# A change to a kernel

A Trainium2 kernel in raw Bass. Each change is traced through the code before it is run; then its result is given, and at the end why.

## The inputs

From the reference program:

~~~python
kernel_name = 'mk_lm_tower_d1_tok_ids4096_r4_ade688'
~~~

The reference program's inputs, by name, type and shape:

~~~text
x: int32 [16, 512]
L0_tok_W: float32 [1024, 4100]
L0_tok_b: float32 [1024]
L0_attn_Win: float32 [128, 1024]
L0_attn_bin: float32 [128]
L0_attn_ln1_w: float32 [4, 128]
L0_attn_ln1_b: float32 [4, 128]
L0_attn_phz_re: float32 [4, 128]
L0_attn_phz_im: float32 [4, 128]
L0_attn_lc_re: float32 [4, 128]
L0_attn_lc_im: float32 [4, 128]
L0_attn_sc_lin: float32 [4, 128]
L0_attn_ln2_w: float32 [4, 128]
L0_attn_ln2_b: float32 [4, 128]
L0_attn_W1: float32 [4, 512, 128]
L0_attn_b1: float32 [4, 512]
L0_attn_W2: float32 [4, 128, 512]
L0_attn_b2: float32 [4, 128]
L0_attn_lnl_w: float32 [128]
L0_attn_lnl_b: float32 [128]
L0_attn_Wout: float32 [1024, 128]
L0_attn_bout: float32 [1024]
L0_ffn_W: float32 [1024, 1024]
L0_ffn_bias: float32 [1024]
L0_ffn_A: float32 [16, 16, 1024]
L0_ffn_Bf: float32 [16, 1024, 16]
L0_ffn_coeffs: float32 [16]
L0_ffn_scales: float32 [16]
~~~

## The kernel

This version passes the check below. Parts that the changes do not touch are left out, as marked.

~~~python
import concourse.bass as bass
from concourse import mybir
from contextlib import ExitStack
P = 128
ABSMAX = bass.bass_isa.ReduceOp.absmax
VOCAB, DIM, DFF, DEPTH = 1024, 128, 512, 4
NSEQ, SEQ = 16, 512
ORDER = 4
EXP = 16 * 16
TILES = NSEQ * SEQ // P
TPS = SEQ // P
STEPS = 2 * TPS
ROUNDS = NSEQ // 2
ROWS = ORDER * (VOCAB + 1)
EPS = 1e-5
ZUP = 256.0
WUP = 4096.0
PCOLS = {}
_at = 0
for _n, _w in (("ln1_w", 4), ("ln1_b", 4), ("phz_re", 4), ("phz_im", 4), ("lc_re", 4), ("lc_im", 4),
               ("sc_lin", 4), ("ln2_w", 4), ("ln2_b", 4), ("b2", 4), ("b1", 16), ("lnl_w", 1),
               ("lnl_b", 1), ("tok_b", 8), ("coeffs", 2), ("scales", 2)):
    PCOLS[_n] = (_at, _w)
    _at += _w
PWIDTH = _at
def program(nc, idx, tok_wt, tok_w, cols, tok_b, win, bin_, w1t, w2t, woutt, bout, ffn_wt, ffn_bias,
# ... lines 27 to 29 left out
    ALU, ACT, AX = mybir.AluOpType, mybir.ActivationFunctionType, mybir.AxisListType
    HV = VOCAB // 2
    VC = VOCAB // P
    FC = DFF // P
    KC = EXP // P
    ctx = ExitStack()
    with ctx:
        def sb(name, shape, dt=f32):
            return ctx.enter_context(nc.sbuf_tensor(name, shape, dt))
        def pb(name, shape, dt=f32):
            return ctx.enter_context(nc.psum_tensor(name, shape, dt))
        def sem(name):
            return ctx.enter_context(nc.semaphore(name))
# ... lines 43 to 50 left out
        w1h = sb("w1h", [P, DEPTH * DFF], f16)
        w1l = sb("w1l", [P, DEPTH * DFF], f16)
        w2 = sb("w2", [P, DEPTH, FC, DIM])
        woh = sb("woh", [P, VOCAB], f16)
        wol = sb("wol", [P, VOCAB], f16)
# ... lines 56 to 63 left out
        G = sb("G", [P, STEPS, VOCAB])
# ... lines 65 to 78 left out
        AR = sb("AR", [P, 3 * VOCAB])
# ... lines 80 to 82 left out
        ezT = [sb("ezT0", [P, 2, VOCAB], f16), sb("ezT1", [P, 2, VOCAB], f16)]
        oh = sb("oh", [P, HV])
        st = {n: sb("st_" + n, [P, TPS, 12]) for n in "cfle"}
        mv = {n: sb("mv_" + n, [P, TPS, 2]) for n in "cfle"}
# ... lines 87 to 90 left out
        TC = pb("TC", [P, SEQ])
        TF = pb("TF", [P, SEQ])
        F1 = [pb("F1a", [P, SEQ]), pb("F1b", [P, SEQ])]
        FO = pb("FO", [P, VOCAB])
        FW = pb("FW", [P, VOCAB])
        wblk = [[H1[:, 4 * b + 2 * n:4 * b + 2 * n + 2, :].rearrange("p a b -> p (a b)").rearrange("p (v j) -> p v j", v=4)
                 for n in range(2)] for b in range(2)]
        ptT = [fg[:, n, :] for n in range(2)]
        pt_rows = [fz[:, :].rearrange("p (t d) -> p t d", t=4), fy[:, :].rearrange("p (t d) -> p t d", t=4)]
        win_sb = conv[:, 4:6, :].rearrange("p a b -> p (a b)")
        winT = ezT[0][:, :, :].rearrange("p a b -> p (a b)").bitcast(f32).rearrange("p (v d) -> p v d", v=VC)
        w1f = w2[:, :, :, :].rearrange("p a b c -> p (a b c)")
        bh, wof, bfs = G[:, 5, 0:HV].bitcast(bf16), G[:, 6, :], G[:, 7, :]
        la = AR[:, 0:2 * VOCAB].rearrange("p (k i) -> p k i", k=KC)
        lb = [AR[:, 2 * VOCAB:3 * VOCAB], ezT[1][:, :, :].rearrange("p a b -> p (a b)").bitcast(f32)]
        wsum = [ezT[0][:, :, :].rearrange("p a b -> p (a b)").bitcast(f32), H1[:, STEPS - 1, :]]
        tmp = [conv[:, 2 * n:2 * n + 2, :].rearrange("p a b -> p (a b)").rearrange("p (l m) -> p l m", l=DEPTH) for n in range(2)]
        lnlb = lzf[:, :]
        weff = we[:, :, :, :].rearrange("p v h o -> p (v h o)").bitcast(f32).rearrange("p (v o) -> p v o", v=VC)
        def S(n, w=DEPTH):
            return sm[:, n:n + w]
        mag2, mag, rad, inv, cs1, sn1, t1, t2, t3, u0r, u0i = (S(4 * n) for n in range(11))
        cm, sm_ = S(44), S(48)
        wmax, wsc, wds = S(52, 3), S(56, 3), S(60, 3)
        bp4, lw = S(64, 1), S(66, 2)
        wmaxp = S(70, 3)
        stw, mvw = S(74, 12), S(86, 2)
        t4 = S(88)
        dmax, dmaxp, wpart = S(92, 3), S(96, 3), S(100, 4)
        bmask, smask = S(104, 3), S(108, 3)
        sparts = S(112, 4)
        def pcol(name, n=0, w=1):
            return par[:, PCOLS[name][0] + n:PCOLS[name][0] + n + w]
        s_par, s_idx, s_rows, s_win, s_w1, s_wo, s_w2, s_weff, s_lora, s_bo = (
            sem(n) for n in ("par_in", "idx_in", "rows_in", "win_in", "w1_in", "wo_in", "w2_in",
                             "ffnw_in", "lora_in", "bout_in"))
        s_wblk = [[sem("wblk_in%d%d" % (b, n)) for n in range(2)] for b in range(2)]
        s_tb, s_bf = sem("tok_b_in"), sem("ffn_bias_in")
        s_const = sem("consts")
        s_idx2 = sem("idx_offset")
        s_dv = sem("dve_setup")
        s_lo_chain = sem("vector_setup_chain")
        s_pl = sem("pool_setup")
        s_rad = sem("radius")
        s_pmag = sem("magnitude")
        s_winc, s_winp, s_winT, s_bpp, s_bp = (sem(n) for n in (
            "win_centred", "win_transposed", "win_t_copied", "bp_product", "bp_done"))
        s_ptp, s_pte, s_ptt, s_ptr = (sem(n) for n in (
            "ptab_product", "ptab_evacuated", "ptab_turned", "ptab_rows"))
        s_ptd = [sem("ptab_out0"), sem("ptab_out1")]
        s_ptl = sem("ptab_out_last")
        s_b1m, s_bom, s_lom = sem("b1_product"), sem("bo_product"), sem("lora_product")
        s_lbs, s_lad, s_max, s_red = sem("lora_b_weighted"), sem("lora_added"), sem("wmax_part"), sem("wmax_all")
        s_hi, s_lo, s_whi, s_wlo = sem("w_hi"), sem("w_lo"), sem("dense_hi"), sem("dense_lo")
        s_fill = sem("g_filled")
        s_scaled = sem("w_scale")
        s_setup = sem("vector_ready")
        s_gT, s_gP = sem("g_token_sum"), sem("g_projected_sum")
        s_ix, s_mv = sem("idx_now_ready"), sem("h1_moved")
        i_st, i_mv, i_ve, i_rs, i_h = (sem("in_" + n) for n in ("stats", "meanvar", "vareps", "rstd", "h"))
        c_st, c_mv, c_ve, c_rs, c_z, c_zT, c_x, c_rot, c_scan, c_prod, c_y, c_yT, c_h = (sem("conv_" + n) for n in (
            "stats", "meanvar", "vareps", "rstd", "z", "zT", "x", "rot", "scan", "prod", "y", "yT", "h"))
        f_st, f_mv, f_ve, f_rs, f_z, f_zT, f_zh, f_zl, f_f1, f_g, f_f2, f_y, f_yT, f_h = (sem("ffn_" + n) for n in (
            "stats", "meanvar", "vareps", "rstd", "z", "zT", "zh", "zl", "f1", "g", "f2", "y", "yT", "h"))
        l_st, l_mv, l_ve, l_rs, l_z, l_zT, l_zh, l_zl = (sem("last_" + n) for n in (
            "stats", "meanvar", "vareps", "rstd", "z", "zT", "zh", "zl"))
        e_wo, e_h2, e_st, e_mv, e_ve, e_rs, e_z, e_zh, e_zl, e_T, e_mm, e_out = (sem("end_" + n) for n in (
            "wo", "h2", "stats", "meanvar", "vareps", "rstd", "z", "zh", "zl", "turned", "mm", "out"))
        s_out = [sem("out_dma0"), sem("out_dma1")]
        s_out_b = sem("out_dma_second_half")
        def after(eng, s, v):
            if not (isinstance(v, int) and v <= 0):
                eng.wait_ge(s, v)
        def held(eng, v):
            return v if isinstance(v, int) else eng.to_reg(v)
        class Round:
            def __init__(self, p):
                n = p if isinstance(p, int) else 3
                self.p = p
                self.layers = n < ROUNDS
                self.first, self.n = n == 0, n
            def lora(self, k):
                return 2 * (k - 3) if self.first and 3 <= k < 3 + VC // 2 else None
            def ffn(self, k):
                return 0 <= STEPS * self.n + k - 1 < STEPS * ROUNDS
            def end(self, k):
                return self.n >= 1 and k < STEPS
            def end_mm(self, k):
                return 0 <= STEPS * (self.n - 1) + k - 1 < TILES
            def end_late(self, k):
                return 0 <= STEPS * (self.n - 1) + k - 2 < TILES
            def gather(self, k):
                return STEPS <= STEPS * self.n + 7 + k < TILES
            def stats(self, k):
                return STEPS <= STEPS * self.n + 6 + k < TILES
            def stats_at(self, k):
                return [n for n in ((0, 1), (), *((m,) for m in range(2, STEPS)))[k] if self.stats(n)] if k < STEPS else []
            def last(self, k):
                return k < 2 and self.n >= 1
            def steps(self):
                return STEPS + 2 if self.n == ROUNDS else STEPS
        def rounds(eng, body):
            body(Round(0))
            body(Round(1))
            with eng.Fori(2, ROUNDS - 1) as p:
                body(Round(p))
            body(Round(ROUNDS - 1))
            body(Round(ROUNDS))
        block = ctx.enter_context(nc.Block())
        @block.sync
        def _(sp):
            tokv = tok_w.rearrange("(v p) j -> p v j", p=P)
            def block_in(b):
                n = 512 if b < 8 else ROWS - 8 * 512
                for half in range(2):
                    if b >= 2:
                        sp.wait_ge(s_ptp, 2 * (b - 2) + half + 1)
                    sp.dma_start(wblk[b % 2][half][:, :, 0:n], tokv[:, 4 * half:4 * half + 4, 512 * b:512 * b + n]).then_inc(s_wblk[b % 2][half], 16)
            def rows_out(b):
                sp.wait_ge(s_ptr, b + 1)
                sp.dma_start(ptab[bass.ds(512 * b, 512), :].rearrange("(t p) d -> p t d", p=P), pt_rows[b % 2]).then_inc(s_ptd[b % 2], 16)
# ... lines 212 to 216 left out
            sp.dma_start(bin_row[:, :], bin_.partition_broadcast(P)).then_inc(s_rows, 16)
            sp.dma_start(bfs, ffn_bias.partition_broadcast(P)).then_inc(s_bf, 16)
            sp.dma_start(w1f, w1t).then_inc(s_w1, 16)
            block_in(1)
            sp.dma_start(wof, woutt).then_inc(s_wo, 16)
            sp.dma_start(bo_row[:, :], bout.partition_broadcast(P)).then_inc(s_bo, 16)
            for b in range(9):
                if b + 2 < 9:
                    block_in(b + 2)
                if b >= 1:
                    rows_out(b - 1)
            sp.wait_ge(s_ptr, 9)
            sp.dma_start(ptab[8 * 512:ROWS, :], pt_rows[0][0:ROWS - 8 * 512, 0, :]).then_inc(s_ptl, 16)
            sp.wait_ge(s_lo, 1)
            sp.dma_start(w2[:, :, :, :], w2t).then_inc(s_w2, 16)
            sp.dma_start(la, lora_a).then_inc(s_lora, 16)
            for q in range(KC):
                sp.dma_start(lb[q], lora_bt[:, q, :]).then_inc(s_lora, 16)
            sp.dma_start(weff[:, :, :], ffn_wt).then_inc(s_weff, 16)
            def body(r):
                for k in range(r.steps()):
                    if r.end_late(k):
                        tau = STEPS * (r.p - 1) + k - 2
                        sp.wait_ge(e_out, 2 * tau + 2)
                        sp.dma_start(out[bass.ds(tau * P, P), HV:VOCAB], oh[:, :]).then_inc(s_out_b, 16)
                    if r.end_mm(k):
                        tau = STEPS * (r.p - 1) + k - 1
                        sp.wait_ge(e_out, 2 * tau + 1)
                        sp.dma_start(out[bass.ds(tau * P, P), 0:HV], h2[(k - 1) % 2][:, 0:HV]).then_inc(s_out[(k - 1) % 2], 16)
            rounds(sp, body)
            sp.wait_ge(s_out[0], 16 * TILES // 2)
# ... lines 248 to 251 left out
            sp.wait_ge(s_ptl, 16)
        @block.gpsimd
        def _(pool):
            nc.gpsimd.memset(ident[:, :], 0.0).then_inc(s_pl, 1)
            nc.gpsimd.memset(eps_t[:, :], EPS)
            nc.gpsimd.memset(mhalf[:, :], -0.5).then_inc(s_const, 1)
            pool.wait_ge(s_pl, 1)
            nc.gpsimd.affine_select(out=ident[:, :], in_=ident[:, :], compare_op=ALU.not_equal, fill=1.0, base=0,
                                    pattern=[[-1, P]], channel_multiplier=1).then_inc(s_const, 1)
            def gather_tok(slot, ix, k):
                nc.gpsimd.indirect_dma_start(G[:, slot, :], None, tok_wt, bass.IndirectOffsetOnAxis(ap=ix[:, k:k + 1].bitcast(u32), axis=0),
                                             compute_op=ALU.add).then_inc(s_gT, 16)
            def gather_proj(slot, ix, first, rows=ROWS):
                nc.gpsimd.indirect_dma_start(pacc[:, slot, :], None, ptab[0:rows, :], bass.IndirectOffsetOnAxis(ap=ix.bitcast(u32), axis=0),
                                             compute_op=ALU.bypass if first else ALU.add).then_inc(s_gP, 16)
            nc.gpsimd.memset(t4, 0.5).then_inc(s_pl, 1)
            pool.wait_ge(s_pl, 2)
            pool.wait_ge(s_dv, 1)
            nc.gpsimd.tensor_tensor(mag, mag2, t4, ALU.pow).then_inc(s_pmag, 1)
            pool.wait_ge(s_idx2, 4)
            nc.gpsimd.tensor_copy(idx_first[:, :, :], idx_sb[:, 0:STEPS, :]).then_inc(s_pl, 1)
            pool.wait_ge(s_pl, 3)
            def first_tokens(s, k):
                if k == 0:
                    pool.wait_ge(s_fill, TPS * (s + 1))
                after(pool, s_gT, 16 * TPS * (ORDER * s + k))
                for t in range(TPS * s, TPS * s + TPS):
                    gather_tok(t, idx_first[:, t, :], k)
            def first_projected(s, k):
                last = ((k + 1) * (VOCAB + 1) - 1) // 512
                pool.wait_ge(s_ptd[0], 16 * min(last // 2 + 1, 4))
                pool.wait_ge(s_ptd[1], 16 * min((last + 1) // 2, 4))
                if last == 8:
                    pool.wait_ge(s_ptl, 16)
                after(pool, s_gP, 16 * (STEPS * k + TPS * s))
                for t in range(TPS * s, TPS * s + TPS):
                    gather_proj(t, idx_first[:, t, k:k + 1], k == 0, (k + 1) * (VOCAB + 1))
            for k in range(ORDER):
                first_tokens(0, k)
            for n in range(2):
                pool.wait_ge(s_max, n + 1)
                nc.gpsimd.partition_all_reduce(wmax[:, n + 1:n + 2], wmaxp[:, n + 1:n + 2], P, ABSMAX).then_inc(s_red, 1)
            def rstd(n, tiles, mvsem, vesem, rssem, v, at=0):
                q = slice(at, at + tiles)
                pool.wait_ge(mvsem, v + 1)
                nc.gpsimd.tensor_tensor(ve[n][:, q], mv[n][:, q, 1], eps_t[:, 0:tiles], ALU.add).then_inc(vesem, 1)
                pool.wait_ge(vesem, v + 1)
                nc.gpsimd.tensor_tensor(rs[n][:, q], ve[n][:, q], mhalf[:, 0:tiles], ALU.pow).then_inc(rssem, 1)
            for k in range(ORDER - 1):
                for s in range(2):
                    first_projected(s, k)
                first_tokens(1, k)
            for t in range(TPS):
                rstd("i", 1, i_mv, i_ve, i_rs, t, t)
            for s in range(2):
                first_projected(s, ORDER - 1)
            def body(r):
                p = r.p
                for k in range(STEPS):
                    def gather_round(kk):
                        if not r.gather(k):
                            return
                        tau, slot = STEPS * p + 7 + k, (7 + k) % STEPS
                        before = held(pool, 64 * tau + 16 * kk)
                        if kk > 0:
                            pool.wait_ge(s_const, 2)
                        pool.wait_ge(s_gT, before)
                        pool.wait_ge(s_gP, before)
                        if kk == 0:
                            nc.gpsimd.tensor_copy(idx_now[:, :], idx_sb[:, bass.ds(tau, 1), :].rearrange("p a b -> p (a b)")).then_inc(s_ix, 1)
                            filled, used = held(pool, tau + 1), held(pool, 2 * (p if k else p - 1) + slot // TPS + 1)
                            copied = held(pool, tau - STEPS + 1)
                            pool.wait_ge(s_const, 2)
                            pool.wait_ge(s_ix, copied)
                            pool.wait_ge(s_fill, filled)
                            pool.wait_ge(i_h, used)
                        gather_tok(slot, idx_now[:, :], kk)
                        gather_proj(slot, idx_now[:, kk:kk + 1], kk == 0)
                    if k == 0:
                        gather_round(0)
                    if r.first and k == 1:
                        for t in range(TPS, STEPS):
                            rstd("i", 1, i_mv, i_ve, i_rs, t, t)
                    if r.layers:
                        rstd("c", TPS, c_mv, c_ve, c_rs, STEPS * p + k)
                    if r.ffn(k):
                        rstd("f", TPS, f_mv, f_ve, f_rs, STEPS * p + k - 1)
                    if r.last(k):
                        rstd("l", TPS, l_mv, l_ve, l_rs, 2 * (p - 1) + k)
                    if k > 0:
                        gather_round(0)
                    if r.layers:
                        u, L = STEPS * p + k, k // 2
                        pool.wait_ge(c_x, u + 1)
                        after(pool, c_y, u)
                        nc.gpsimd.tensor_tensor(cxc, cx, cosT[:, L, :], ALU.mult).then_inc(c_rot, 1)
                        nc.gpsimd.tensor_tensor(cxs, cx, sinT[:, L, :], ALU.mult).then_inc(c_rot, 1)
                    gather_round(1)
                    if k == 0:
                        gather_round(2)
                    if r.end(k):
                        rstd("e", 1, e_mv, e_ve, e_rs, STEPS * (p - 1) + k)
                    if k > 0:
                        gather_round(2)
                    gather_round(3)
                    if r.first and k == 0:
                        first_tokens(1, ORDER - 1)
                    if r.first and k == 2:
                        pool.wait_ge(s_max, 3)
                        nc.gpsimd.partition_all_reduce(dmax, dmaxp, P, ABSMAX).then_inc(s_red, 1)
                    for n in r.stats_at(k):
                        rstd("i", 1, i_mv, i_ve, i_rs, STEPS * p + 6 + n, (6 + n) % STEPS)
            rounds(pool, body)
        @block.scalar
        def _(act):
            act.wait_ge(s_winp, 1)
            nc.scalar.activation(winT.rearrange("p v d -> p (v d)"), FO[:, :], ACT.Copy).then_inc(s_winT, 1)
            act.wait_ge(s_pmag, 1)
            nc.scalar.activation(rad, mag, ACT.Tanh).then_inc(s_rad, 1)
            def fill(slot):
                nc.scalar.activation(G[:, slot, :], tokb_row[:, :], ACT.Copy).then_inc(s_fill, 1)
            act.wait_ge(s_tb, 16)
            for t in range(TPS):
                fill(t)
            def high(dst, src, n):
                nc.scalar.activation(dst, src, ACT.Identity, scale=wsc[:, n:n + 1]).then_inc(s_hi, 1)
            def rows_copied(b):
                act.wait_ge(s_ptt, b + 1)
                if b >= 2:
                    act.wait_ge(s_ptd[b % 2], 16 * (b // 2))
                w = ROWS - 8 * 512
                if b < 8:
                    nc.scalar.activation(pt_rows[b % 2].rearrange("p t d -> p (t d)"), (TC, TF)[b % 2][:, :], ACT.Copy).then_inc(s_ptr, 1)
                else:
                    nc.scalar.activation(pt_rows[0][0:w, 0, :], TC[0:w, 0:P], ACT.Copy).then_inc(s_ptr, 1)
            act.wait_ge(s_bp, 1)
            for b in range(9):
                n = 512 if b < 8 else ROWS - 8 * 512
                act.wait_ge(s_ptp, 2 * b + 2)
                if b >= 2:
                    act.wait_ge(s_ptt, b - 1)
                nc.scalar.activation(ptT[b % 2][:, 0:n], F1[b % 2][:, 0:n], ACT.Identity, bias=bp4).then_inc(s_pte, 1)
                if b >= 1:
                    rows_copied(b - 1)
                if b == 3:
                    act.wait_ge(s_scaled, 1)
                    high(w1h[:, :], w1f, 1)
                    act.wait_ge(s_scaled, 2)
                    high(woh[:, :], wof, 2)
                if b == 4:
                    act.wait_ge(s_setup, 1)
                    for t in range(TPS, STEPS):
                        fill(t)
            rows_copied(8)
            def dense_high(v):
                act.wait_ge(s_lad, v + 1)
                act.wait_ge(s_scaled, 3)
                nc.scalar.activation(we[:, v, 0, :], wsum[v % 2], ACT.Identity, scale=wsc[:, 0:1]).then_inc(s_whi, 1)
            def body(r):
                p = r.p
                for k in range(STEPS):
                    u, uf, tau, L, Lf = STEPS * p + k, STEPS * p + k - 1, STEPS * (p - 1) + k, k // 2, (k - 1) % STEPS // 2
                    if r.layers:
                        act.wait_ge(c_zT, u + 1)
                        after(act, c_yT, u)
                        nc.scalar.activation(cx, TC[:, :], ACT.Silu, bias=pcol("ln1_b", L), scale=pcol("ln1_w", L)).then_inc(c_x, 1)
                    if r.ffn(k):
                        act.wait_ge(f_zT, uf + 1)
                        after(act, f_f1, 4 * uf)
                        nc.scalar.activation(fzh[:, :], TF[:, :], ACT.Copy, scale=ZUP).then_inc(f_zh, 1)
                    if k > 0 and r.lora(k - 1) is not None:
                        dense_high(r.lora(k - 1) + 1)
                    if r.last(k):
                        act.wait_ge(l_zT, 2 * (p - 1) + k + 1)
                        if r.n >= 2:
                            act.wait_ge(e_wo, STEPS * (p - 2) + TPS * (k + 1))
                        nc.scalar.activation(lzh[k][:, :], TC[:, :], ACT.Copy, scale=ZUP).then_inc(l_zh, 1)
                    if r.ffn(k):
                        for c in range(FC):
                            act.wait_ge(f_f1, 4 * uf + c + 1)
                            after(act, f_f2, uf)
                            nc.scalar.activation(fg[:, c, :], F1[c % 2][:, :], ACT.Silu, bias=b1p[:, FC * Lf + c:FC * Lf + c + 1],
                                                 scale=wds[:, 1:2]).then_inc(f_g, 1)
                    def end_high():
                        act.wait_ge(e_T, tau + 1)
                        after(act, e_mm, 2 * tau - 2)
                        nc.scalar.activation(ezT[k % 2][:, 0, :], FW[:, :], ACT.Copy, scale=ZUP).then_inc(e_zh, 1)
                    if r.end(k) and k > 0:
                        end_high()
                    if r.ffn(k):
                        act.wait_ge(f_f2, uf + 1)
                        after(act, f_yT, uf)
                        if r.last(k):
                            act.wait_ge(l_zT, 2 * (p - 1) + k + 1)
                        nc.scalar.activation(fy[:, :], TF[:, :], ACT.Identity, bias=pcol("b2", Lf)).then_inc(f_y, 1)
                    if r.end(k) and k == 0:
                        end_high()
                    if r.lora(k) is not None:
                        dense_high(r.lora(k))
                    if r.n < ROUNDS - 1:
                        act.wait_ge(s_mv, u + 1)
                        fill(k)
            rounds(act, body)
        @block.tensor
        def _(pe):
            mm = nc.tensor.matmul
            def turn(dst, src, n):
                for t in range(n):
                    last = nc.tensor.transpose(dst[:, P * t:P * t + P], src[:, P * t:P * t + P], ident[:, :])
                return last
# ... lines 462 to 470 left out
            def bias_products():
                pe.wait_ge(s_w1, 16)
                for L in range(DEPTH):
                    for c in range(FC):
                        n = FC * L + c
                        last = mm(FO[:, n:n + 1], w1f[:, P * n:P * n + P], pcol("ln2_b", L), start=True, stop=True)
                last.then_inc(s_b1m, 1)
                pe.wait_ge(s_wo, 16)
                pe.wait_ge(s_dv, 3)
                for n in range(2):
                    last = mm(FW[:, n * HV:n * HV + HV], lnlb, wof[:, n * HV:n * HV + HV], start=True, stop=True)
                last.then_inc(s_bom, 1)
            def turn_block(b):
                pe.wait_ge(s_pte, b + 1)
                if b >= 2:
                    pe.wait_ge(s_ptr, b - 1)
                dst = (TC, TF)[b % 2]
                if b < 8:
                    turn(dst, ptT[b % 2], 4).then_inc(s_ptt, 1)
                else:
                    w = ROWS - 8 * 512
                    nc.tensor.transpose(dst[0:w, 0:P], ptT[b % 2][:, 0:w], ident[:, :]).then_inc(s_ptt, 1)
# ... lines 493 to 496 left out
                for half in range(2):
                    pe.wait_ge(s_wblk[b % 2][half], 16 * (b // 2 + 1))
                    for v in range(4):
                        last = mm(F1[b % 2][:, 0:n], winT[:, 4 * half + v, :], wblk[b % 2][half][:, v, 0:n],
                                  start=half == 0 and v == 0, stop=half == 1 and v == 3)
                    last.then_inc(s_ptp, 1)
                if b >= 1:
                    turn_block(b - 1)
                if b == 1:
                    bias_products()
            turn_block(8)
            pe.wait_ge(s_ptr, 9)
            pe.wait_ge(s_lo, 2)
            def split3(dst, wh, wl, ah, al, start, stop):
                mm(dst, wh, ah, start=start, stop=False)
                mm(dst, wl, ah, start=False, stop=False)
                return mm(dst, wh, al, start=False, stop=stop)
            def lora(v):
                pe.wait_ge(s_lora, 16 * (1 + KC))
                pe.wait_ge(s_lbs, 1)
                after(pe, s_lad, v)
                for n in range(2):
                    for q in range(KC):
                        last = mm(FO[:, n * HV:n * HV + HV], la[:, q, P * v:P * v + P], lb[q][:, n * HV:n * HV + HV],
                                  start=q == 0, stop=q == KC - 1)
                last.then_inc(s_lom, 1)
            def body(r):
                p = r.p
                for k in range(STEPS + 1 if r.n == ROUNDS else STEPS):
                    u, uf, tau, Lf = STEPS * p + k, STEPS * p + k - 1, STEPS * (p - 1) + k, (k - 1) % STEPS // 2
                    def project():
                        s, t = k // TPS, k % TPS
                        pe.wait_ge(l_zl, 2 * (p - 1) + s + 1)
                        after(pe, e_zh, tau)
                        after(pe, e_zl, tau)
                        for n in range(2):
                            o = slice(n * HV, n * HV + HV)
                            mm(FW[:, o], lzh[s][:, P * t:P * t + P], woh[:, o], start=True, stop=False)
                            mm(FW[:, o], lzh[s][:, P * t:P * t + P], wol[:, o], start=False, stop=False)
                            last = mm(FW[:, o], lzl[s][:, P * t:P * t + P], woh[:, o], start=False, stop=True)
                        last.then_inc(e_wo, 1)
                    def z_conv():
                        pe.wait_ge(c_z, u + 1)
                        after(pe, c_h, u)
                        turn(TC, cz, TPS).then_inc(c_zT, 1)
                    def z_ffn():
                        pe.wait_ge(f_z, uf + 1)
                        after(pe, f_h, uf)
                        turn(TF, fz, TPS).then_inc(f_zT, 1)
                    def z_last():
                        v = 2 * (p - 1) + k
                        pe.wait_ge(l_z, v + 1)
                        if r.layers:
                            pe.wait_ge(c_x, u + 1)
                        elif k == 1:
                            pe.wait_ge(l_zl, v)
                        else:
                            pe.wait_ge(c_h, u)
                        turn(TC, fy, TPS).then_inc(l_zT, 1)
# ... lines 556 to 574 left out
                    def up(c):
                        after(pe, f_g, 4 * uf + c - 1)
                        w = slice(DFF * Lf + P * c, DFF * Lf + P * c + P)
                        split3(F1[c % 2][:, :], w1h[:, w], w1l[:, w], fzh[:, :], fzl[:, :], True, True).then_inc(f_f1, 1)
                    def z_end():
                        pe.wait_ge(e_z, tau + 1)
                        turn(FW, ez, VC).then_inc(e_T, 1)
                    def down(c):
                        pe.wait_ge(f_g, 4 * uf + c + 1)
                        return mm(TF[:, :], w2[:, Lf, c, :], fg[:, c, :], start=c == 0, stop=c == FC - 1)
# ... lines 585 to 599 left out
                    if r.first and k == 1:
                        pe.wait_ge(s_w2, 16)
                    if r.ffn(k):
                        pe.wait_ge(f_zl, uf + 1)
# ... lines 604 to 641 left out
        def _(dve):
            V = nc.vector
            done = [0]
            def chain(ins):
                done[0] += 1
                ins.then_inc(s_lo_chain, 1)
                dve.wait_ge(s_lo_chain, done[0])
# ... lines 649 to 655 left out
            chain(V.bn_aggr(mvw, stw))
            V.tensor_scalar(win_sb, win_sb, mvw[:, 0:1], None, ALU.subtract).then_inc(s_winc, 1)
            dve.wait_ge(s_idx, 16)
            for k in range(ORDER):
# ... lines 660 to 670 left out
            for q in range(3):
                chain(V.tensor_copy(bh, bfs))
                if q == 0:
                    chain(V.tensor_scalar(bias_parts[:, :], bh, bmask[:, 0:1], None, ALU.mult))
                else:
                    chain(V.scalar_tensor_tensor(out=bias_parts[:, :], in0=bh, scalar=bmask[:, q:q + 1], in1=bias_parts[:, :],
                                                 op0=ALU.mult, op1=ALU.add))
                if q < 2:
                    chain(V.tensor_tensor(bfs, bfs, bh, ALU.subtract))
            dve.wait_ge(s_b1m, 1)
            chain(V.tensor_tensor(b1p[:, :], FO[:, 0:DEPTH * FC], pcol("b1", 0, DEPTH * FC), ALU.add))
            for L in range(DEPTH):
                chain(V.tensor_scalar(w1f[:, DFF * L:DFF * L + DFF], w1f[:, DFF * L:DFF * L + DFF], pcol("ln2_w", L), None, ALU.mult))
            V.tensor_reduce(wmaxp[:, 1:2], w1f, AX.X, ALU.max, apply_absolute_value=True).then_inc(s_max, 1)
            dve.wait_ge(s_bom, 1)
            dve.wait_ge(s_bo, 16)
            chain(V.tensor_tensor(bo_row[:, :], bo_row[:, :], FW[:, :], ALU.add))
            chain(V.tensor_scalar(wof, wof, pcol("lnl_w"), None, ALU.mult))
            V.tensor_reduce(wmaxp[:, 2:3], wof, AX.X, ALU.max, apply_absolute_value=True).then_inc(s_max, 1)
            def scale(n):
                if n > 0:
                    dve.wait_ge(s_red, n)
                chain(V.tensor_scalar(wmax[:, n:n + 1], wmax[:, n:n + 1], 1e-30, None, ALU.max))
                chain(V.tensor_scalar(wds[:, n:n + 1], wmax[:, n:n + 1], 1.0 / (WUP * ZUP), None, ALU.mult))
                chain(V.reciprocal(wsc[:, n:n + 1], wmax[:, n:n + 1]))
                chain(V.tensor_scalar(wsc[:, n:n + 1], wsc[:, n:n + 1], WUP, None, ALU.mult))
                V.nop().then_inc(s_scaled, 1)
            for n in (1, 2):
                scale(n)
            dve.wait_ge(s_hi, 1)
            V.scalar_tensor_tensor(out=w1l[:, :], in0=w1f, scalar=wsc[:, 1:2], in1=w1h[:, :], op0=ALU.mult, op1=ALU.subtract).then_inc(s_lo, 1)
            dve.wait_ge(s_hi, 2)
            chain(V.scalar_tensor_tensor(out=wol[:, :], in0=wof, scalar=wsc[:, 2:3], in1=woh[:, :], op0=ALU.mult, op1=ALU.subtract))
            V.nop().then_inc(s_setup, 1)
            chain(V.tensor_tensor(lw, pcol("coeffs", 0, 2), pcol("scales", 0, 2), ALU.mult))
            dve.wait_ge(s_pmag, 1)
            chain(V.tensor_scalar(inv, mag, 1e-30, None, ALU.max))
            chain(V.reciprocal(t3, inv))
            chain(V.tensor_scalar(inv, mag, 0.0, None, ALU.is_equal))
            chain(V.tensor_tensor(t1, pcol("phz_re", 0, 4), t3, ALU.mult))
            chain(V.tensor_tensor(cs1, t1, inv, ALU.add))
            chain(V.tensor_tensor(sn1, pcol("phz_im", 0, 4), t3, ALU.mult))
            chain(V.tensor_tensor(t1, cs1, cs1, ALU.mult))
            chain(V.tensor_tensor(t2, sn1, sn1, ALU.mult))
            chain(V.tensor_tensor(t3, t1, t2, ALU.add))
            chain(V.tensor_scalar(t3, t3, -0.5, 1.5, ALU.mult, ALU.add))
# ... lines 717 to 719 left out
            chain(V.tensor_tensor(t2, sm_, pcol("lc_im", 0, 4), ALU.mult))
            chain(V.tensor_tensor(u0r, t1, t2, ALU.subtract))
            chain(V.tensor_tensor(t1, sm_, pcol("lc_re", 0, 4), ALU.mult))
            chain(V.tensor_tensor(t2, cm, pcol("lc_im", 0, 4), ALU.mult))
# ... lines 724 to 728 left out
            while m < SEQ:
# ... lines 730 to 733 left out
                chain(V.tensor_tensor(tmp[1][:, :, 0:m], S0, s4, ALU.mult))
                chain(V.tensor_tensor(cosT[:, :, m:2 * m], tmp[0][:, :, 0:m], tmp[1][:, :, 0:m], ALU.subtract))
                chain(V.tensor_tensor(tmp[0][:, :, 0:m], S0, c4, ALU.mult))
                chain(V.tensor_tensor(tmp[1][:, :, 0:m], C0, s4, ALU.mult))
                chain(V.tensor_tensor(sinT[:, :, m:2 * m], tmp[0][:, :, 0:m], tmp[1][:, :, 0:m], ALU.add))
                chain(V.tensor_tensor(t1, cm, cm, ALU.mult))
                chain(V.tensor_tensor(t2, sm_, sm_, ALU.mult))
                chain(V.tensor_tensor(t3, cm, sm_, ALU.mult))
                chain(V.tensor_tensor(cs1, t1, t2, ALU.subtract))
                chain(V.tensor_tensor(sn1, t1, t2, ALU.add))
                chain(V.tensor_scalar(sn1, sn1, -1.0, 2.0, ALU.mult, ALU.add))
                chain(V.tensor_tensor(cm, cs1, sn1, ALU.mult))
                chain(V.tensor_scalar(t3, t3, 2.0, None, ALU.mult))
                chain(V.tensor_tensor(sm_, t3, sn1, ALU.mult))
                m *= 2
            V.nop().then_inc(s_lo, 1)
            dve.wait_ge(s_rad, 1)
            dve.wait_ge(s_rows, 16)
            def norm_stats(n, src, tiles, width, s_stat, s_mean, v):
                parts = max(1, width // 512)
                for t in range(tiles):
                    for q in range(parts):
                        w = width // parts
                        last = V.bn_stats(st[n][:, t, 6 * q:6 * q + 6], src(t)[:, q * w:q * w + w])
                last.then_inc(s_stat, 1)
                done_v = held(dve, v + 1)
                dve.wait_ge(s_const, 2)
                dve.wait_ge(s_stat, done_v)
                for t in range(tiles):
                    last = V.bn_aggr(mv[n][:, t, :], st[n][:, t, 0:6 * parts])
                last.then_inc(s_mean, 1)
            def normalise(n, dst, hs):
                for t in range(TPS):
                    last = V.tensor_scalar(dst[:, P * t:P * t + P], hs(t), mv[n][:, t, 0:1], rs[n][:, t:t + 1],
                                           ALU.subtract, ALU.mult)
                return last
            def tile_stats(slot, tau):
                whole = STEPS * ORDER * 16
                dve.wait_ge(s_gT, whole // 2 if isinstance(tau, int) and tau < TPS else
                            whole if isinstance(tau, int) and tau < STEPS else 64 * tau + 64)
                for q in range(2):
                    last = V.bn_stats(st["i"][:, slot, 6 * q:6 * q + 6], G[:, slot, q * HV:q * HV + HV])
                last.then_inc(i_st, 1)
                done_v = held(dve, tau + 1)
                dve.wait_ge(s_const, 2)
                dve.wait_ge(i_st, done_v)
                V.bn_aggr(mv["i"][:, slot, :], st["i"][:, slot, :]).then_inc(i_mv, 1)
            for t in range(TPS):
                tile_stats(t, t)
            for b in range(2):
                dve.wait_ge(s_ptd[b], 64)
            dve.wait_ge(s_ptl, 16)
            def body(r):
                p = r.p
                for k in range(r.steps()):
                    u, uf, tau, L, Lf = STEPS * p + k, STEPS * p + k - 1, STEPS * (p - 1) + k, k // 2, (k - 1) % STEPS // 2
                    layers, ffn, end = r.layers, r.ffn(k), r.end(k)
                    hc, hf = h[k % 2], h[(k - 1) % 2]
                    flat = lambda a: a[:, :, :].rearrange("p t d -> p (t d)")
                    if r.first and k == 1:
                        for t in range(TPS, STEPS):
                            tile_stats(t, t)
# ... lines 796 to 829 left out
                    def low_halves(f, l):
                        if f and ffn:
                            dve.wait_ge(f_zh, uf + 1)
                            after(dve, f_f1, 4 * uf)
                            V.scalar_tensor_tensor(out=fzl[:, :], in0=TF[:, :], scalar=ZUP, in1=fzh[:, :],
                                                   op0=ALU.mult, op1=ALU.subtract).then_inc(f_zl, 1)
                        if l and r.last(k):
                            dve.wait_ge(l_zh, 2 * (p - 1) + k + 1)
                            V.scalar_tensor_tensor(out=lzl[k][:, :], in0=TC[:, :], scalar=ZUP, in1=lzh[k][:, :],
                                                   op0=ALU.mult, op1=ALU.subtract).then_inc(l_zl, 1)
                    if r.end_late(k):
                        te = tau - 2
# ... lines 842 to 845 left out
                    def end_sum():
                        dve.wait_ge(e_wo, tau + 1)
                        if not (r.n == 1 and k < 2):
                            dve.wait_ge(s_out[k % 2], 16 * ((STEPS // 2) * (p - 1) + k // 2))
                            dve.wait_ge(e_out, 2 * tau - 2)
                        dve.wait_ge(s_mv, tau + 1)
                        V.scalar_tensor_tensor(out=h2[k % 2], in0=FW[:, :], scalar=wds[:, 2:3], in1=H1[:, k, :],
                                               op0=ALU.mult, op1=ALU.add).then_inc(e_h2, 1)
                        dve.wait_ge(e_h2, tau + 1)
                        norm_stats("e", lambda t: h2[k % 2], 1, VOCAB, e_st, e_mv, tau)
                    def end_z():
                        dve.wait_ge(e_rs, tau + 1)
                        after(dve, e_T, tau)
                        V.tensor_scalar(ez, h2[k % 2], mv["e"][:, 0, 0:1], rs["e"][:, 0:1], ALU.subtract, ALU.mult).then_inc(e_z, 1)
                    def end_low():
                        dve.wait_ge(e_zh, tau + 1)
                        V.scalar_tensor_tensor(out=ezT[k % 2][:, 1, :], in0=FW[:, :], scalar=ZUP, in1=ezT[k % 2][:, 0, :],
                                               op0=ALU.mult, op1=ALU.subtract).then_inc(e_zl, 1)
                    def move():
                        if r.first and k == STEPS - 1:
                            dve.wait_ge(s_wlo, VC)
                        V.tensor_tensor(H1[:, k, :], G[:, k, :], bo_row[:, :], ALU.add).then_inc(s_mv, 1)
                    def scans():
                        rb = rad[:, L:L + 1].to_broadcast([P, SEQ])
                        for n, (src, dst, u0) in enumerate(((cxc, cur, u0r), (cxs, cui, u0i))):
                            dve.wait_ge(c_rot, 2 * u + n + 1)
                            V.tensor_tensor_scan(dst, rb, src, u0[:, L:L + 1], ALU.mult, ALU.add).then_inc(c_scan, 1)
                    def back():
                        for n, (src, dst, tab) in enumerate(((cur, cxc, cosT), (cui, cxs, sinT))):
                            dve.wait_ge(c_scan, 2 * u + n + 1)
                            V.scalar_tensor_tensor(out=dst, in0=src, scalar=pcol("sc_lin", L), in1=tab[:, L, :],
                                                   op0=ALU.mult, op1=ALU.mult).then_inc(c_prod, 1)
                        dve.wait_ge(c_prod, 2 * u + 2)
                        V.tensor_tensor(cy, cxc, cxs, ALU.add).then_inc(c_y, 1)
                    def lora_sum(v):
                        dve.wait_ge(s_weff, 16)
                        dve.wait_ge(s_lom, v + 1)
                        after(dve, s_wlo, v - 1)
                        V.tensor_tensor(wsum[v % 2], weff[:, v, :], FO[:, :], ALU.add).then_inc(s_lad, 1)
                    def lora_low(v):
                        dve.wait_ge(s_whi, v + 1)
                        V.scalar_tensor_tensor(out=we[:, v, 1, :], in0=wsum[v % 2], scalar=wsc[:, 0:1], in1=we[:, v, 0, :],
                                               op0=ALU.mult, op1=ALU.subtract).then_inc(s_wlo, 1)
                    def largest():
                        if k == 0:
                            dve.wait_ge(s_lora, 16 * (1 + KC))
                            for q in range(KC):
                                chain(V.tensor_scalar(lb[q], lb[q], lw[:, q:q + 1], None, ALU.mult))
                            V.nop().then_inc(s_lbs, 1)
                            chain(V.tensor_reduce(dmaxp[:, 1:2], la, AX.XY, ALU.max, apply_absolute_value=True))
                            for q in range(KC):
# ... lines 897 to 902 left out
                        if k == 2:
                            V.tensor_reduce(dmaxp[:, 0:1], wpart, AX.X, ALU.max, apply_absolute_value=True).then_inc(s_max, 1)
                    def dense_scale():
                        dve.wait_ge(s_red, 3)
                        chain(V.tensor_tensor(t1[:, 0:1], dmax[:, 1:2], dmax[:, 2:3], ALU.mult))
                        chain(V.scalar_tensor_tensor(out=wmax[:, 0:1], in0=t1[:, 0:1], scalar=float(EXP), in1=dmax[:, 0:1], op0=ALU.mult, op1=ALU.add))
# ... lines 909 to 921 left out
                    def out_half():
                        tp = tau - 1
                        dve.wait_ge(e_mm, 2 * tp + 1)
                        hb = h2[(k - 1) % 2][:, 0:HV]
                        V.scalar_tensor_tensor(out=hb, in0=FO[:, 0:HV], scalar=wds[:, 0:1], in1=hb, op0=ALU.mult, op1=ALU.add).then_inc(e_out, 1)
                    def conv_sum():
                        dve.wait_ge(c_yT, u + 1)
                        V.tensor_tensor(flat(hc), flat(hc), TC[:, :], ALU.add).then_inc(c_h, 1)
                    def ffn_sum():
                        dve.wait_ge(f_yT, uf + 1)
                        V.tensor_tensor(fy[:, :] if Lf == DEPTH - 1 else flat(hf), flat(hf), TF[:, :], ALU.add).then_inc(f_h, 1)
# ... lines 933 to 988 left out
def kernel(x, L0_tok_W, L0_tok_b, L0_attn_Win, L0_attn_bin, L0_attn_ln1_w, L0_attn_ln1_b, L0_attn_phz_re,
# ... lines 990 to 1022 left out
    args = [nc.dram_tensor(n, v.shape, mybir.dt.from_np(v.dtype), kind="ExternalInput").ap() for n, v in arrays.items()]
    out = nc.dram_tensor("out", (NSEQ * SEQ, VOCAB), mybir.dt.float32, kind="ExternalOutput").ap()
    ptab = nc.dram_tensor("ptab", (ROWS, DIM), mybir.dt.float32, kind="Internal").ap()
# ... lines 1026 to 1029 left out
~~~

## The check

Each version is built for the chip and then run in the instruction-level simulator with its race detector on. The run must end, and the outputs must be finite and agree with the reference within bounds. A version can fail by a data race, a semaphore race, a deadlock, NaN or inf, wrong values, a read of memory that it has not written, or a refusal by the build. The simulator fills memory that was never written with NaN and refuses most reads of bytes that still belong to an earlier tile.

## Change 1, to the kernel above

~~~diff
--- before.py
+++ after.py
@@ -100,13 +100,13 @@
         win_sb = conv[:, 4:6, :].rearrange("p a b -> p (a b)")
         winT = ezT[0][:, :, :].rearrange("p a b -> p (a b)").bitcast(f32).rearrange("p (v d) -> p v d", v=VC)
         w1f = w2[:, :, :, :].rearrange("p a b c -> p (a b c)")
-        bh, wof, bfs = G[:, 5, 0:HV].bitcast(bf16), G[:, 6, :], G[:, 7, :]
         la = AR[:, 0:2 * VOCAB].rearrange("p (k i) -> p k i", k=KC)
         lb = [AR[:, 2 * VOCAB:3 * VOCAB], ezT[1][:, :, :].rearrange("p a b -> p (a b)").bitcast(f32)]
         wsum = [ezT[0][:, :, :].rearrange("p a b -> p (a b)").bitcast(f32), H1[:, STEPS - 1, :]]
         tmp = [conv[:, 2 * n:2 * n + 2, :].rearrange("p a b -> p (a b)").rearrange("p (l m) -> p l m", l=DEPTH) for n in range(2)]
         lnlb = lzf[:, :]
         weff = we[:, :, :, :].rearrange("p v h o -> p (v h o)").bitcast(f32).rearrange("p (v o) -> p v o", v=VC)
+        wof, bfs, bh = weff[:, 0, :], weff[:, 1, :], weff[:, 2, 0:HV].bitcast(bf16)
         def S(n, w=DEPTH):
             return sm[:, n:n + w]
         mag2, mag, rad, inv, cs1, sn1, t1, t2, t3, u0r, u0i = (S(4 * n) for n in range(11))
@@ -144,7 +144,6 @@
         s_hi, s_lo, s_whi, s_wlo = sem("w_hi"), sem("w_lo"), sem("dense_hi"), sem("dense_lo")
         s_fill = sem("g_filled")
         s_scaled = sem("w_scale")
-        s_setup = sem("vector_ready")
         s_gT, s_gP = sem("g_token_sum"), sem("g_projected_sum")
         s_ix, s_mv = sem("idx_now_ready"), sem("h1_moved")
         i_st, i_mv, i_ve, i_rs, i_h = (sem("in_" + n) for n in ("stats", "meanvar", "vareps", "rstd", "h"))
@@ -227,11 +226,12 @@
                     rows_out(b - 1)
             sp.wait_ge(s_ptr, 9)
             sp.dma_start(ptab[8 * 512:ROWS, :], pt_rows[0][0:ROWS - 8 * 512, 0, :]).then_inc(s_ptl, 16)
-            sp.wait_ge(s_lo, 1)
-            sp.dma_start(w2[:, :, :, :], w2t).then_inc(s_w2, 16)
             sp.dma_start(la, lora_a).then_inc(s_lora, 16)
             for q in range(KC):
                 sp.dma_start(lb[q], lora_bt[:, q, :]).then_inc(s_lora, 16)
+            sp.wait_ge(s_lo, 1)
+            sp.dma_start(w2[:, :, :, :], w2t).then_inc(s_w2, 16)
+            sp.wait_ge(s_lo, 2)
             sp.dma_start(weff[:, :, :], ffn_wt).then_inc(s_weff, 16)
             def body(r):
                 for k in range(r.steps()):
@@ -286,25 +286,31 @@
                 after(pool, s_gP, 16 * (STEPS * k + TPS * s))
                 for t in range(TPS * s, TPS * s + TPS):
                     gather_proj(t, idx_first[:, t, k:k + 1], k == 0, (k + 1) * (VOCAB + 1))
-            for k in range(ORDER):
-                first_tokens(0, k)
-            for n in range(2):
-                pool.wait_ge(s_max, n + 1)
-                nc.gpsimd.partition_all_reduce(wmax[:, n + 1:n + 2], wmaxp[:, n + 1:n + 2], P, ABSMAX).then_inc(s_red, 1)
             def rstd(n, tiles, mvsem, vesem, rssem, v, at=0):
                 q = slice(at, at + tiles)
                 pool.wait_ge(mvsem, v + 1)
                 nc.gpsimd.tensor_tensor(ve[n][:, q], mv[n][:, q, 1], eps_t[:, 0:tiles], ALU.add).then_inc(vesem, 1)
                 pool.wait_ge(vesem, v + 1)
                 nc.gpsimd.tensor_tensor(rs[n][:, q], ve[n][:, q], mhalf[:, 0:tiles], ALU.pow).then_inc(rssem, 1)
-            for k in range(ORDER - 1):
+            def first_projected_both(k):
                 for s in range(2):
                     first_projected(s, k)
-                first_tokens(1, k)
+            first_tokens(0, 0)
+            first_tokens(0, 1)
+            first_projected_both(0)
+            first_tokens(0, 2)
+            for n in range(2):
+                pool.wait_ge(s_max, n + 1)
+                nc.gpsimd.partition_all_reduce(wmax[:, n + 1:n + 2], wmaxp[:, n + 1:n + 2], P, ABSMAX).then_inc(s_red, 1)
+            first_projected_both(1)
+            first_tokens(0, 3)
+            first_projected_both(2)
             for t in range(TPS):
                 rstd("i", 1, i_mv, i_ve, i_rs, t, t)
-            for s in range(2):
-                first_projected(s, ORDER - 1)
+            first_tokens(1, 0)
+            first_projected(0, ORDER - 1)
+            first_tokens(1, 1)
+            first_projected(1, ORDER - 1)
             def body(r):
                 p = r.p
                 for k in range(STEPS):
@@ -355,7 +361,8 @@
                         gather_round(2)
                     gather_round(3)
                     if r.first and k == 0:
-                        first_tokens(1, ORDER - 1)
+                        first_tokens(1, 2)
+                        first_tokens(1, 3)
                     if r.first and k == 2:
                         pool.wait_ge(s_max, 3)
                         nc.gpsimd.partition_all_reduce(dmax, dmaxp, P, ABSMAX).then_inc(s_red, 1)
@@ -371,7 +378,7 @@
             def fill(slot):
                 nc.scalar.activation(G[:, slot, :], tokb_row[:, :], ACT.Copy).then_inc(s_fill, 1)
             act.wait_ge(s_tb, 16)
-            for t in range(TPS):
+            for t in range(STEPS):
                 fill(t)
             def high(dst, src, n):
                 nc.scalar.activation(dst, src, ACT.Identity, scale=wsc[:, n:n + 1]).then_inc(s_hi, 1)
@@ -393,16 +400,11 @@
                 nc.scalar.activation(ptT[b % 2][:, 0:n], F1[b % 2][:, 0:n], ACT.Identity, bias=bp4).then_inc(s_pte, 1)
                 if b >= 1:
                     rows_copied(b - 1)
-                if b == 3:
-                    act.wait_ge(s_scaled, 1)
-                    high(w1h[:, :], w1f, 1)
-                    act.wait_ge(s_scaled, 2)
-                    high(woh[:, :], wof, 2)
-                if b == 4:
-                    act.wait_ge(s_setup, 1)
-                    for t in range(TPS, STEPS):
-                        fill(t)
             rows_copied(8)
+            act.wait_ge(s_scaled, 1)
+            high(w1h[:, :], w1f, 1)
+            act.wait_ge(s_scaled, 2)
+            high(woh[:, :], wof, 2)
             def dense_high(v):
                 act.wait_ge(s_lad, v + 1)
                 act.wait_ge(s_scaled, 3)
@@ -695,13 +697,6 @@
                 chain(V.reciprocal(wsc[:, n:n + 1], wmax[:, n:n + 1]))
                 chain(V.tensor_scalar(wsc[:, n:n + 1], wsc[:, n:n + 1], WUP, None, ALU.mult))
                 V.nop().then_inc(s_scaled, 1)
-            for n in (1, 2):
-                scale(n)
-            dve.wait_ge(s_hi, 1)
-            V.scalar_tensor_tensor(out=w1l[:, :], in0=w1f, scalar=wsc[:, 1:2], in1=w1h[:, :], op0=ALU.mult, op1=ALU.subtract).then_inc(s_lo, 1)
-            dve.wait_ge(s_hi, 2)
-            chain(V.scalar_tensor_tensor(out=wol[:, :], in0=wof, scalar=wsc[:, 2:3], in1=woh[:, :], op0=ALU.mult, op1=ALU.subtract))
-            V.nop().then_inc(s_setup, 1)
             chain(V.tensor_tensor(lw, pcol("coeffs", 0, 2), pcol("scales", 0, 2), ALU.mult))
             dve.wait_ge(s_pmag, 1)
             chain(V.tensor_scalar(inv, mag, 1e-30, None, ALU.max))
@@ -746,7 +741,6 @@
                 chain(V.tensor_scalar(t3, t3, 2.0, None, ALU.mult))
                 chain(V.tensor_tensor(sm_, t3, sn1, ALU.mult))
                 m *= 2
-            V.nop().then_inc(s_lo, 1)
             dve.wait_ge(s_rad, 1)
             dve.wait_ge(s_rows, 16)
             def norm_stats(n, src, tiles, width, s_stat, s_mean, v):
@@ -780,6 +774,12 @@
                 V.bn_aggr(mv["i"][:, slot, :], st["i"][:, slot, :]).then_inc(i_mv, 1)
             for t in range(TPS):
                 tile_stats(t, t)
+            for n in (1, 2):
+                scale(n)
+            dve.wait_ge(s_hi, 1)
+            V.scalar_tensor_tensor(out=w1l[:, :], in0=w1f, scalar=wsc[:, 1:2], in1=w1h[:, :], op0=ALU.mult, op1=ALU.subtract).then_inc(s_lo, 1)
+            dve.wait_ge(s_hi, 2)
+            V.scalar_tensor_tensor(out=wol[:, :], in0=wof, scalar=wsc[:, 2:3], in1=woh[:, :], op0=ALU.mult, op1=ALU.subtract).then_inc(s_lo, 1)
             for b in range(2):
                 dve.wait_ge(s_ptd[b], 64)
             dve.wait_ge(s_ptl, 16)
~~~

### Trace

1. The hunks in order:
   - Views: `wof`, `bfs` and `bh` leave `G[:, 6]`, `G[:, 7]`, `G[:, 5]` for `weff[:, 0]`, `weff[:, 1]`, `weff[:, 2, 0:HV]`, which are bytes of `we`.
   - `s_setup` is deleted.
   - SP: the `la` and `lb` loads go ahead of the `s_lo` wait. The `weff` load gains `sp.wait_ge(s_lo, 2)`.
   - Pool: first-round token gathers, projected gathers, the two all-reduces and `rstd("i")` are interleaved in a new order.
   - Pool body: `first_tokens(1, 2)` joins `first_tokens(1, 3)` at round 0, k = 0.
   - ACT: all eight `fill` calls come first. Both `high` calls move after `rows_copied(8)`.
   - DVE: `scale(1)`, `scale(2)`, `w1l` and `wol` move behind the tables and `tile_stats(0..3)`. The second `s_lo` increment is now on `wol` instead of a `nop`.

2. The new views. `weff` is `we` as f32 [P, 8, 1024], so slices 0 and 1 hold 1024 floats each. 512 floats of slice 2 give 1024 bf16, the shape `bh` had. `weff` is bound on the line before, so the names resolve. No tensor grows. Starts are multiples of 4 KiB, so operand alignment holds.

3. Can the `ffn_wt` load overwrite `wof`, `bfs` or `bh` while still in use? Accesses to `wof`: SP DMA (`s_wo`), PE in `bias_products` (`s_bom`, awaited by DVE), the chained DVE scaling, the DVE reduce, ACT `high(woh[:, :], wof, 2)` (`s_hi` 2, awaited by DVE), and finally the `wol` instruction. That instruction does `.then_inc(s_lo, 1)`, and SP waits for `s_lo` 2 before `sp.dma_start(weff[:, :, :], ffn_wt)`. Apart from SP's load of `bfs` (`s_bf`, awaited by DVE), `bfs` and `bh` are used only in chained DVE instructions earlier. All are finished at `s_lo` 2. The first write to `we` as f16 is `dense_high`, behind `s_lad`, which is behind `s_weff` 16. That closes it.

4. Does `s_lo` have ambiguous increments? There are two, `w1l` then `wol`, both on DVE, with `dve.wait_ge(s_hi, 2)` between. The Trainium skill's PSUM page says VectorE's queue is strict FIFO. Value 1 means `w1l` done, value 2 means both. At value 1 the `w2t` load overwrites `w1f`: its readers are PE (`s_b1m`), the earlier DVE scalings and reduce, ACT `high` (`s_hi` 1) and `w1l` itself, all done. PE waits `s_lo` 2 before the body, so `w1h`, `w1l`, `woh` and `wol` are all in place. `wol` is no longer chained, but the printed DVE code does not read or rewrite it later.

5. Early `la` and `lb` loads: who holds `AR` and `ezT[1]` then? They go out after `s_ptr` 9. That value follows PE's `bias_products`, which waits `s_dv` 3, so DVE work up to the increment that brings `s_dv` to 3 is covered. Printed DVE setup lines after it touch, among others, `w1f`, `wof`, `bo_row`, `sm` scratch, `conv`, `cosT` and `sinT`, and neither `AR` nor `ezT[1]`. `winT` is `ezT[0]`, not `ezT[1]`, so PE's block products do not meet `lb[1]`. Other views of `AR`, if any, are in left-out lines (near the allocation); no guess is made. Printed lines show no conflict.

6. Fills. ACT now writes `G[:, 4..7]` early. The former hazard was `bh`, `bfs` and `wof` in slots 5 to 7, and those have left. `s_fill` reaches 8 by ACT order. `first_tokens(0, 0)` waits 4 and `first_tokens(1, 0)` waits 8. Body fills start at 9 exactly as before, behind `s_mv`. Closed by `pool.wait_ge(s_fill, TPS * (s + 1))`.

7. Gather counts on Pool. `first_tokens(s, k)` waits 64·(4s + k) on `s_gT`: issue order (0,0), (0,1), (0,2), (0,3), (1,0), (1,1), then (1,2), (1,3) gives 0, 64, 128, 192, 256, 320, 384, 448. It rises by one batch each time, so each accumulate follows a completed one, as the DMA page requires. `first_projected` waits 16·(8k + 4s): (0,0), (1,0), (0,1), (1,1), (0,2), (1,2), (0,3), (1,3) gives 0, 64, 128, 192, 256, 320, 384, 448. Also right. `tile_stats(0..3)` waits `s_gT` 256, the full count of the slot 0..3 batches. Nothing of (1,0) can be counted into it, because (1,0) itself waits 256.

8. Rows of `ptab` read before they land? k = 0: last = 2, `s_ptd[0]` 32 and `s_ptd[1]` 16, blocks 0 to 2, rows below 1536; the gather sees rows below 1025. k = 1: last = 4, 48 and 32, blocks 0 to 4 for 2050 rows. k = 2: last = 6, 64 and 48, blocks 0 to 6 for 3075 rows. k = 3: 64, 64 and `s_ptl`. Two stores on one `s_ptd` do not overlap, as `rows_copied` waits for the former store before refilling `pt_rows`.

9. Deadlock, setup part. Pool after (0,1) waits for table stores. Those need SP, PE and ACT in the block loop; ACT's loop has lost its waits on `s_scaled` and `s_setup`, so it no longer needs Pool's all-reduces. PE's `bias_products` at b = 1 needs `s_w1`, `s_wo` and `s_dv` 3. DVE then reaches `s_max` 1 and 2 without waiting on a gather in any printed line. Pool's all-reduces follow, setting `s_red` 1 and 2.

10. Deadlock, late setup. DVE: tables, `s_rad` (early on ACT), `tile_stats` at `s_gT` 256. Pool reaches (0,3) after the reduces and `first_projected_both(1)`, which needs only stores. Then DVE gives `i_mv` 1..4, and Pool's `rstd` proceeds. DVE `scale(1)` finds `s_red` 1 already set. ACT ends its loop: `rows_copied(8)` needs `s_ptt` 9, issued by PE before it waits `s_lo`. ACT then does `high` on `s_scaled` 1 and 2, DVE writes `w1l` and `wol`, and PE and SP pass `s_lo` 2. No cycle.

11. Round 0. DVE at k = 1 runs `tile_stats(4..7)` with `s_gT` 512. Pool issues (1,2) and (1,3) at the end of k = 0, whose waits are on DVE and ACT work of k = 0. `dve.wait_ge(s_gT, ...)` at 512 comes only in k = 1, and Pool's `rstd` for tiles 4..7 comes at its own k = 1. Part of DVE's body is left out, but the last batch already stood at this place; only one more batch precedes it.

12. Scratch after the DVE move. `scale` uses `wmax`, `wds`, `wsc` at columns 52 to 62. The table code uses columns 0 to 51 in its printed lines. `wmax` is written by Pool before `s_red`. The nop on `s_scaled` follows a chain wait. `s_setup` has no printed user left.

13. Weighing: no fault found. The riskiest new access is `ffn_wt` landing on `weff` over `wof`, closed by `sp.wait_ge(s_lo, 2)`. The next riskiest is the early `la` load into `AR`, where allocation lines are left out. The forecast is a pass.

Verdict before the run: it passes the check (chance of passing: 86 in 100).

### Result

The version passed the check.

## Why change 1 passed

A near version failed with a semaphore race:

~~~text
SemaphoreRace: SP (I-115) waits for semaphore $143 w_lo >= 1, which can be met by DVE (I-8311) (incremented it to 1) and also by DVE (I-8314) (incremented it to 3): on hardware the wait may pass after either.
~~~

From that version to this one:

~~~diff
--- before.py
+++ after.py
@@ -509,5 +509,5 @@
             turn_block(8)
             pe.wait_ge(s_ptr, 9)
-            pe.wait_ge(s_lo, 3)
+            pe.wait_ge(s_lo, 2)
             def split3(dst, wh, wl, ah, al, start, stop):
                 mm(dst, wh, ah, start=start, stop=False)
@@ -781,5 +781,4 @@
             dve.wait_ge(s_hi, 2)
             V.scalar_tensor_tensor(out=wol[:, :], in0=wof, scalar=wsc[:, 2:3], in1=woh[:, :], op0=ALU.mult, op1=ALU.subtract).then_inc(s_lo, 1)
-            V.nop().then_inc(s_lo, 1)
             for b in range(2):
                 dve.wait_ge(s_ptd[b], 64)
~~~

The riskiest point is SP's wait for `s_lo` 1, which lets `w2t` overwrite `w1f`. This version has two increments, each on the compute instruction that produces the data: `w1l`, then `wol`. The PSUM page of the Trainium skill says VectorE's queue is strict FIFO and that an engine-attached update fires on completion, so value 1 can only mean `w1l` has finished.

The near version added `V.nop().then_inc(s_lo, 1)` after an unchained `wol` and made PE wait for 3. The same page says a nop waits only until prior instructions are dispatched, so its increment can fire while they are still running. `dve.wait_ge(s_hi, 2)` waits for ACT, not for `w1l`. The message fits: the wait for 1 "can be met by" I-8311 (to 1) and I-8314 (to 3). These are likely `w1l` and the nop. The message names no increment to 2, as expected for a FIFO-ordered `wol`. Removing the nop and lowering PE's wait to 2 removes the second candidate.

The kernel before the change also put an `s_lo` increment on a nop. There `wol` was inside `chain(...)`, as were the table instructions, and each chain waits for completion on `s_lo_chain`, so the nop came after `w1l` had finished.

On a chip. No chip run of this version is shown, and a pass in the simulator leaves that open.

The trace in hindsight. The forecast was right. Step 4 decided it: it asked whether `s_lo` had ambiguous increments, counted two on DVE compute instructions and relied on the FIFO queue. It did not say that a nop as second carrier, without a chain wait, would break this, although step 1 noted the nop's removal. The recounts of steps 7 and 8 hold: both gather sequences run 0 to 448 by 64, and the block limits are 2, 4, 6 and 8. Step 5 (other views of `AR`) and step 11 (DVE's body) rested partly on left-out lines; the pass settles those doubts for the simulator only.

To carry over. When a change moves or unchains DVE work that ends in a semaphore increment, check whether the increment sits on the compute instruction or on a nop; a nop whose increment stands for that work, or follows increments on compute instructions of the same semaphore and is not ordered after the waits that do not count it, needs a completion wait or an explicit drain before it, since it does not wait for prior work to finish.
